# A change to a kernel

A Trainium2 kernel in Tile for eight cores. Each change is traced through the code before it is run; then its result is given, and at the end why.

## The inputs

From the reference program:

~~~python
kernel_name = 'mk_seq_postln_d1_jaxref_r8_57fcf7'
~~~

The reference program's inputs, by name, type and shape, before any split over the cores:

~~~text
L0_attn_x: bfloat16 [8, 1024, 128]
L0_attn_W_up: bfloat16 [128, 512]
L0_attn_conv_w: bfloat16 [4, 256]
L0_attn_conv_b: bfloat16 [256]
L0_attn_Wq: bfloat16 [64, 4, 4]
L0_attn_Wk: bfloat16 [64, 4, 4]
L0_attn_Wv: bfloat16 [64, 4, 4]
L0_attn_W_ig: bfloat16 [768, 4]
L0_attn_b_ig: bfloat16 [4]
L0_attn_W_fg: bfloat16 [768, 4]
L0_attn_b_fg: bfloat16 [4]
L0_attn_norm_w: bfloat16 [256]
L0_attn_skip: bfloat16 [256]
L0_attn_W_down: bfloat16 [256, 128]
L0_ffn_gate_w: bfloat16 [16, 128]
L0_ffn_ws_in: bfloat16 [128, 128]
L0_ffn_vs_in: bfloat16 [128, 128]
L0_ffn_ws_out: bfloat16 [128, 128]
L0_ffn_e_win: bfloat16 [16, 128, 64]
L0_ffn_e_vin: bfloat16 [16, 128, 64]
L0_ffn_e_wout: bfloat16 [16, 64, 128]
~~~

## The kernel

This version passes the check below.

~~~python
import contextlib
import numpy as np
import ml_dtypes
import concourse.bass as bass
import concourse.tile as tile
from concourse import mybir
BF = mybir.dt.bfloat16
F32 = mybir.dt.float32
ACT = mybir.ActivationFunctionType
ALU = mybir.AluOpType
AX = mybir.AxisListType
NEG = -1.0e30
def input_shard_spec():
    return {"L0_attn_x": (("core_a", "core_b", "hbm"), None, None)}
def _consts():
    p = np.arange(128)
    ident = np.eye(128)
    cmat = ident - (p[:, None] // 64 == p[None, :] // 64) / 64.0
    bdmask = (p[:, None] // 4 == np.arange(32)[None, :]).astype(np.float64)
    stack_i = (p[:, None] % 32 == np.arange(32)[None, :]).astype(np.float64)
    maskneg = np.where(p[:, None] > p[None, :], NEG, 0.0)
    cb = np.concatenate([ident, cmat, bdmask, stack_i, maskneg], axis=1)
    sel_g = np.zeros((128, 8, 128))
    for c in range(8):
        for m in range(2):
            for hh in range(2):
                sel_g[m * 64 + c * 4 + 2 * m + hh, c, hh * 64:hh * 64 + 64] = 1
    tri = (p[:, None] <= p[None, :]).astype(np.float64)
    z1 = np.zeros((128, 1))
    o1 = np.ones((128, 1))
    k32 = np.arange(32)
    headsel = np.zeros((128, 128))
    dmask = np.zeros((128, 16))
    headsel[:32] = (k32[:, None] % 2) == (p[None, :] // 64)
    dmask[:32] = (k32[:, None] // 2) == np.arange(16)[None, :]
    sel32 = np.zeros((128, 32))
    sel32[:32] = np.eye(32)
    nmid = -((p // 32) % 2 == 1).astype(np.float64)[:, None]
    cf = np.concatenate([ident, z1, -tri, o1, tri, headsel, dmask, sel32, nmid], axis=1)
    return cb.astype(ml_dtypes.bfloat16), cf.astype(np.float32), sel_g.reshape(128, -1).astype(ml_dtypes.bfloat16)
def kernel(tc, ins, outs):
    nc = tc.nc
    PE, V, S, G, SP = nc.tensor, nc.vector, nc.scalar, nc.gpsimd, nc.sync
    out = outs[0][:]
    I = {k[3:]: v[:] for k, v in ins.items()}
    cb_np, cf_np, cs_np = _consts()
    cb_d = nc.inline_tensor(cb_np, name="cb_table")
    cf_d = nc.inline_tensor(cf_np, name="cf_table")
    cs_d = nc.inline_tensor(cs_np, name="cs_table")
    with contextlib.ExitStack() as st:
        cp = st.enter_context(tc.tile_pool(name="cp", bufs=1))
        wp = st.enter_context(tc.tile_pool(name="wp", bufs=3))
        fp = st.enter_context(tc.tile_pool(name="fp", bufs=7))
        pp = st.enter_context(tc.psum_pool(name="pp", bufs=3))
        dp = st.enter_context(tc.tile_pool(name="dp", bufs=1, space=bass.MemoryType.DRAM))
        st.enter_context(tc.manual_schedule(engines={mybir.EngineType.PE, mybir.EngineType.Activation, mybir.EngineType.Pool}))
        def bank(dtype=F32, tag="x"):
            return pp.tile([128, 512 if dtype == F32 else 1024], dtype, tag=tag, name=tag, bufs=6 if tag == "x" else 2)
        def ct(shape, dtype, name):
            return cp.tile(shape, dtype, name=name, tag=name)
        def mm(o, l, r, start=True, stop=True, grp=False):
            PE.matmul(o, l, r, start=start, stop=stop, skip_group_check=grp)
        x_sb = ct([128, 4, 2, 128], BF, "x_sb")
        xv = I["attn_x"][0].rearrange("(q p j) d -> p q j d", q=4, p=128, j=2)
        cb = ct([128, cb_np.shape[1]], BF, "cb")
        cf = ct([128, cf_np.shape[1]], F32, "cf")
        w_up = ct([128, 512], BF, "w_up")
        cs = ct([128, 8, 128], BF, "cs")
        cw = ct([128, 1024], BF, "cw")
        convb = ct([128, 2], BF, "convb")
        w3 = ct([128, 3, 2, 4], BF, "w3")
        wg = ct([128, 6, 8], BF, "wg")
        bg = ct([1, 8], BF, "bg")
        nw = ct([128, 2], BF, "nw")
        sk = ct([128, 2], BF, "sk")
        w_dn = ct([128, 2, 128], BF, "w_dn")
        gw = ct([16, 128], BF, "gw")
        win = ct([128, 18, 64], BF, "win")
        vin = ct([128, 18, 64], BF, "vin")
        wout = ct([128, 9, 128], BF, "wout")
        S.preload_act_table_set("silu_and_others")
        ones = ct([128, 512], BF, "ones")
        V.memset(cw[:], 0.0)
        V.memset(ones[:], 1.0)
        SP.dma_start(out=x_sb[:, 0:2], in_=xv[:, 0:2])
        S.dma_start(out=cw[0:1, :], in_=I["attn_conv_w"].flatten().unsqueeze(0))
        SP.dma_start(out=w_up[:], in_=I["attn_W_up"])
        S.dma_start(out=cb[:], in_=cb_d[:])
        SP.dma_start(out=x_sb[:, 2:4], in_=xv[:, 2:4])
        for i, n in enumerate(("attn_Wq", "attn_Wk", "attn_Wv")):
            (S, SP, S)[i].dma_start(out=w3[:, i], in_=I[n].rearrange("(m g) o d -> (g o) m d", m=2))
        SP.dma_start(out=wg[:, :, 0:4], in_=I["attn_W_ig"].rearrange("(k p) h -> p k h", p=128))
        SP.dma_start(out=wg[:, :, 4:8], in_=I["attn_W_fg"].rearrange("(k p) h -> p k h", p=128))
        xTp = ct([128, 3 + 1024], BF, "xTp")
        G.memset(xTp[:, 0:3], 0.0)
        G.dma_start(out=convb[:], in_=I["attn_conv_b"].rearrange("(m p) -> p m", m=2))
        G.dma_start(out=bg[:, 0:4], in_=I["attn_b_ig"].unsqueeze(0))
        G.dma_start(out=bg[:, 4:8], in_=I["attn_b_fg"].unsqueeze(0))
        SP.dma_start(out=cf[:], in_=cf_d[:])
        SP.dma_start(out=cs[:].rearrange("p c m -> p (c m)"), in_=cs_d[:])
        G.dma_start(out=nw[:], in_=I["attn_norm_w"].rearrange("(m p) -> p m", m=2))
        G.dma_start(out=sk[:], in_=I["attn_skip"].rearrange("(m p) -> p m", m=2))
        SP.dma_start(out=w_dn[:], in_=I["attn_W_down"].rearrange("(m p) d -> p m d", m=2))
        SP.dma_start(out=gw[:], in_=I["ffn_gate_w"])
        SP.dma_start(out=win[:, 16:18], in_=I["ffn_ws_in"].rearrange("d (e h) -> d e h", e=2))
        SP.dma_start(out=vin[:, 16:18], in_=I["ffn_vs_in"].rearrange("d (e h) -> d e h", e=2))
        SP.dma_start(out=wout[:, 8], in_=I["ffn_ws_out"])
        SP.dma_start(out=win[:, 0:16], in_=I["ffn_e_win"].rearrange("e d h -> d e h"))
        SP.dma_start(out=vin[:, 0:16], in_=I["ffn_e_vin"].rearrange("e d h -> d e h"))
        SP.dma_start(out=wout[:, 0:8], in_=I["ffn_e_wout"].rearrange("(j e) h d -> (e h) j d", e=2))
        ident, cmat = cb[:, 0:128], cb[:, 128:256]
        bdmask, stack_i, maskneg = cb[:, 256:288], cb[:, 288:320], cb[:, 320:448]
        eye0_f, ntri1_f, tri_f = cf[:, 0:129], cf[:, 129:258], cf[:, 258:386]
        identf = cf[:, 0:128]
        headsel_f, dmask_f = cf[0:32, 386:514], cf[0:32, 514:530]
        sel32_f, nmid = cf[:, 530:562], cf[:, 562:563]
        v_sb = ct([128, 8, 4, 65], BF, "v_sb")
        G.memset(v_sb[:, :, :, 64:65], 1.0)
        negc = ct([128, 128], F32, "negc")
        G.memset(negc[:], NEG)
        eps5 = ct([128, 1], F32, "eps5")
        G.memset(eps5[:], 1e-5)
        mhalf = ct([128, 8], F32, "mhalf")
        G.memset(mhalf[:], -0.5)
        rA = ct([1, 2, 4, 9], F32, "rA")
        G.memset(rA[:], NEG)
        one1 = ct([1, 1], F32, "one1")
        G.memset(one1[:], 1.0)
        t = bank(tag="op")
        for _ in range(6):
            mm(t[:], ones[:, 0:128], ones[:])
        wc = ct([128, 2, 4, 128], BF, "wc")
        tw = [bank(), bank()]
        for m in range(2):
            mm(tw[m][:].rearrange("p (k c) -> p k c", k=4), ones[:, 0:128], cw[:].rearrange("p (k m c) -> p m k c", k=4, m=2)[:, m])
        for m in range(2):
            V.tensor_tensor(wc[:, m], tw[m][:].rearrange("p (k c) -> p k c", k=4),
                            w_up[:, m * 128:(m + 1) * 128].unsqueeze(1).to_broadcast([128, 4, 128]), ALU.mult)
        def xtr(h):
            t = bank(BF)
            for q in range(2):
                for j in range(2):
                    PE.transpose(t[:, (q * 2 + j) * 128:(q * 2 + j + 1) * 128], x_sb[:, 2 * h + q, j, :], ident)
            S.copy(
                xTp[:, 3 + h * 512:3 + (h + 1) * 512].rearrange("d (q p j) -> d q p j", q=2, j=2),
                t[:, 0:512].rearrange("d (q j p) -> d q p j", q=2, j=2),
            )
        xT = xTp[:, 3:3 + 1024]
        szT = ct([128, 2, 1024], BF, "szT")
        xaT = ct([128, 2, 1024], BF, "xaT")
        bT = ct([128, 2, 1024], BF, "bT")
        def zproj(h):
            hs = slice(h * 512, (h + 1) * 512)
            for m in range(2):
                t = bank()
                mm(t[:], w_up[:, 256 + m * 128:256 + (m + 1) * 128], xT[:, hs])
                S.activation(szT[:, m, hs], t[:], ACT.Silu)
        def conv(h, m):
            t = bank()
            for i in range(4):
                mm(t[:], wc[:, m, i], xTp[:, h * 512 + i:h * 512 + i + 512], i == 0, i == 3)
            hs = slice(h * 512, (h + 1) * 512)
            S.activation(xaT[:, m, hs], t[:], ACT.Silu, bias=convb[:, m:m + 1])
        bd = ct([128, 6, 32, 4], BF, "bd")
        def BD(i, m):
            return bd[:, i * 2 + m].rearrange("p g d -> p (g d)")
        xtr(0)
        G.tensor_tensor(
            bd[:],
            w3[:].rearrange("p a m d -> p (a m) d").unsqueeze(2).to_broadcast([128, 6, 32, 4]),
            bdmask.unsqueeze(1).unsqueeze(3).to_broadcast([128, 6, 32, 4]),
            ALU.mult,
        )
        xtr(1)
        conv(0, 0)
        conv(0, 1)
        zproj(0)
        asb = ct([128, 2, 128], BF, "asb")
        mvt = ct([128, 2, 128], BF, "mvt")
        wgx = ct([128, 2, 8], BF, "wgx")
        wgv = ct([128, 2, 8], BF, "wgv")
        wupT = ct([128, 2, 128], BF, "wupT")
        wuv = ct([128, 264], BF, "wuv")
        tb = bank(BF)
        for m in range(2):
            PE.transpose(tb[:, m * 128:(m + 1) * 128], w_up[:, m * 128:(m + 1) * 128], ident)
        V.tensor_copy(wupT[:].rearrange("p m c -> p (m c)"), tb[:, 0:256])
        conv(1, 0)
        tf, tg = bank(), bank()
        for m in range(2):
            mm(tf[:, m * 128:(m + 1) * 128], BD(2, m), cmat)
            mm(tf[:, 256 + m * 128:256 + (m + 1) * 128], BD(0, m), BD(1, m))
        for m in range(2):
            mm(tg[:, 16 + m * 8:24 + m * 8], BD(2, m), wg[:, 4 + m, :])
        for m in range(2):
            mm(tg[:, m * 8:8 + m * 8], BD(0, m), wg[:, m, :], True, False)
            mm(tg[:, m * 8:8 + m * 8], BD(1, m), wg[:, 2 + m, :], False, True)
        V.tensor_copy(wgv[:].rearrange("p m c -> p (m c)"), tg[:, 16:32])
        V.tensor_copy(mvt[:].rearrange("p m c -> p (m c)"), tf[:, 0:256])
        V.tensor_copy(wgx[:].rearrange("p m c -> p (m c)"), tg[:, 0:16])
        V.tensor_scalar(asb[:].rearrange("p m c -> p (m c)"), tf[:, 256:512], 0.125, None, ALU.mult)
        zproj(1)
        conv(1, 1)
        t = bank()
        for m in range(2):
            mm(t[:, 256:264], wupT[:, m], wgv[:, m], m == 0, m == 1)
        for m in range(2):
            mm(t[:, m * 128:(m + 1) * 128], wupT[:, m], mvt[:, m])
        V.tensor_copy(wuv[:], t[:, 0:264])
        kt = ct([128, 8, 256], BF, "kt")
        def ktrans(cq):
            t = bank(BF)
            for ci in range(4):
                c = cq * 4 + ci
                for m in range(2):
                    PE.transpose(t[:, (ci * 2 + m) * 128:(ci * 2 + m + 1) * 128], xaT[:, m, c * 128:(c + 1) * 128], ident)
            V.tensor_copy(kt[:, 4 * cq:4 * cq + 4].rearrange("p c k -> p (c k)"), t[:, 0:1024])
        wds = ct([128, 2, 2, 128], BF, "wds")
        rx = ct([128, 144], BF, "rx")
        rw = ct([128, 4, 144], BF, "rw")
        sumg = ct([128, 16], F32, "sumg")
        wdT = ct([128, 4, 128], BF, "wdT")
        for a, wgt in ((0, nw), (1, sk)):
            for m in range(2):
                G.tensor_scalar(wds[:, a, m], w_dn[:, m], wgt[:, m:m + 1], None, ALU.mult)
        G.tensor_copy(rx[:, 0:128], ident)
        G.tensor_copy(rw[:, :, 0:128], wds[:].rearrange("p a m c -> p (a m) c"))
        def router_weights():
            tb = bank(BF)
            PE.transpose(tb[:, 512:528], gw[:], ident[0:16, 0:16])
            for a in range(2):
                for m in range(2):
                    k = (a * 2 + m) * 128
                    PE.transpose(tb[:, k:k + 128], wds[:, a, m], ident)
            V.tensor_scalar(rx[:, 128:144], tb[:, 512:528], -0.5, None, ALU.mult)
            V.tensor_copy(wdT[:].rearrange("p m c -> p (m c)"), tb[:, 0:512])
            t = bank()
            mm(t[:, 64:80], ones[:, 0:128], rx[:, 128:144])
            for k in range(4):
                mm(t[:, k * 16:(k + 1) * 16], wdT[:, k], rx[:, 128:144])
            V.tensor_copy(rw[:, :, 128:144], t[:, 0:64].rearrange("p (m e) -> p m e", m=4))
            V.tensor_copy(sumg[:], t[:, 64:80])
        ktrans(0)
        G.tensor_tensor(bT[:, 0], xaT[:, 0], szT[:, 0], ALU.mult)
        gp = bank()
        gpc = gp[:, 0:64].rearrange("p (t c h) -> p c t h", t=2, c=8)
        mm(gpc, ones[0:1, 0:128], bg[:].rearrange("o (t h) -> o t h", t=2).unsqueeze(1).to_broadcast([1, 8, 2, 4]), True, False, True)
        for c in range(8):
            mm(gpc[:, c], xT[:, c * 128:(c + 1) * 128], wuv[:, 256:264], False, False, True)
        for m in range(2):
            for c in range(8):
                mm(gpc[:, c], xaT[:, m, c * 128:(c + 1) * 128], wgx[:, m], False, m == 1 and c == 7, True)
        gv = gp[:, 0:64].rearrange("p (t k) -> p t k", t=2)
        S.preload_act_table_set("natural_log_exp_and_others")
        ig4 = ct([128, 4, 32], F32, "ig4")
        ex = ct([128, 32], F32, "ex")
        S.activation(ex[:], gv[:, 1], ACT.Abs)
        V.tensor_copy(ig4[:], gv[:, 0].unsqueeze(1).to_broadcast([128, 4, 32]))
        S.activation(ex[:], ex[:], ACT.Exp, scale=-1.0)
        S.activation(ex[:], ex[:], ACT.Ln, bias=1.0)
        lf4 = ct([128, 4, 32], F32, "lf4")
        V.scalar_tensor_tensor(
            lf4[:], gv[:, 1].unsqueeze(1).to_broadcast([128, 4, 32]), 0.0,
            ex[:].unsqueeze(1).to_broadcast([128, 4, 32]), ALU.min, ALU.subtract)
        lf4f = lf4[:].rearrange("p r k -> p (r k)")
        ig4f = ig4[:].rearrange("p r k -> p (r k)")
        qT = ct([128, 2, 1024], BF, "qT")
        def vproj(cp_):
            t = bank()
            for ci in range(2):
                c = cp_ * 2 + ci
                mm(t[:, ci * 256:(ci + 1) * 256], xT[:, c * 128:(c + 1) * 128], wuv[:, 0:256])
            S.copy(v_sb[:, 2 * cp_:2 * cp_ + 2, :, 0:64].rearrange("p c h d -> p (c h) d"),
                   t[:].rearrange("p (k d) -> p k d", d=64))
        def qproj(h, m):
            t = bank()
            hs = slice(h * 512, (h + 1) * 512)
            mm(t[:], asb[:, m], xaT[:, m, hs])
            S.copy(qT[:, m, hs], t[:])
        router_weights()
        qproj(0, 0)
        qproj(0, 1)
        alb = bank(tag="op")
        mm(alb[:, 0:129], ig4f, eye0_f, True, False)
        mm(alb[:, 0:129], lf4f, ntri1_f, False, True)
        alT = ct([128, 129], F32, "alT")
        V.tensor_copy(alT[:], alb[:, 0:129])
        cm = ct([128, 128], F32, "cm")
        V.tensor_tensor_scan(cm[:], alT[:, 0:128], negc[:], NEG, ALU.max, ALU.max)
        bb = bank(tag="op")
        mm(bb[:, 0:128], lf4f, tri_f)
        vproj(0)
        vproj(1)
        rp = bank()
        mm(rp[0:1, 32:64], alT[:, 128:129], sel32_f)
        mm(rp[0:1, 0:32], cm[:, 127:128], sel32_f)
        V.tensor_copy(
            rA[:, :, :, 1:9].rearrange("o t h c -> o t c h"),
            rp[0:1, 0:64].rearrange("o (t c h) -> o t c h", t=2, c=8),
        )
        prow = ct([1, 4, 9], F32, "prow")
        V.tensor_tensor_scan(
            prow[:].rearrange("o h c -> o (h c)"),
            rA[:, 0].rearrange("o h c -> o (h c)"),
            rA[:, 1].rearrange("o h c -> o (h c)"), NEG, ALU.max, ALU.add)
        prep = ct([1, 4, 8, 4], F32, "prep")
        V.tensor_copy(prep[:], prow[:, :, 0:8].rearrange("o h c -> o c h").unsqueeze(1).to_broadcast([1, 4, 8, 4]))
        qproj(1, 0)
        qproj(1, 1)
        rq = bank()
        mm(rq[:, 0:1], prep[:].rearrange("o r c h -> o (r c h)"), one1[:])
        pc = ct([128, 1], F32, "pc")
        V.tensor_copy(pc[:], rq[:, 0:1])
        nml = ct([128, 128], F32, "nml")
        V.tensor_scalar(nml[:], cm[:], pc[:, 0:1], -1.0, ALU.max, ALU.mult)
        mhi = ct([128, 128], BF, "mhi")
        V.tensor_copy(mhi[:], nml[:])
        mst = ct([128, 128], BF, "mst")
        V.scalar_tensor_tensor(mst[:], mhi[:], nmid, nml[:], ALU.mult, ALU.add)
        ec = ct([128, 2], F32, "ec")
        V.tensor_scalar(ec[:, 0:1], cm[:, 127:128], pc[:, 0:1], -1.0, ALU.max, ALU.mult)
        ahi = ct([128, 128], BF, "ahi")
        ast = ct([128, 128], BF, "ast")
        G.tensor_copy(ahi[:], alT[:, 0:128])
        amd = ct([128, 128], F32, "amd")
        G.tensor_scalar(amd[:], ahi[:], nmid, None, ALU.mult)
        G.tensor_tensor(ast[:], amd[:], alT[:, 0:128], ALU.add)
        md = ct([32, 128], F32, "md")
        V.tensor_tensor(md[:], nml[0:32], bb[0:32, 0:128], ALU.subtract)
        we = ct([32, 2, 128], F32, "we")
        S.activation(we[:, 0], alT[0:32, 0:128], ACT.Exp, bias=ec[0:32, 0:1])
        S.activation(ec[:, 1:2], pc[:], ACT.Exp, bias=ec[:, 0:1])
        S.activation(we[:, 1], md[:], ACT.Exp)
        dk = ct([32, 16], F32, "dk")
        V.tensor_scalar(dk[:], dmask_f, ec[0:32, 1:2], None, ALU.mult)
        D = ct([128, 4, 2, 512], BF, "D")
        dps = {}
        def decay_a(i):
            t = dps[i] = [bank(), bank()]
            for r in range(2):
                mm(t[r][:].rearrange("p (k s) -> p k s", s=128), ident,
                   maskneg.unsqueeze(1).to_broadcast([128, 4, 128]), True, False, True)
            for r in range(2):
                rows = slice(r * 64, r * 64 + 64)
                sel = stack_i[rows, i * 8:(i + 1) * 8].rearrange("p (k r) -> p k r", r=2)[:, :, r:r + 1]
                mm(t[r][:].rearrange("p (k s) -> p k s", s=128), ast[rows, :], sel.to_broadcast([64, 4, 128]), False, False, True)
        def decay_b(i):
            t = dps[i]
            for k in range(4):
                for r in range(2):
                    rows = slice(r * 64, r * 64 + 64)
                    kk = i * 8 + 2 * k + r
                    mm(t[r][:, k * 128:(k + 1) * 128], stack_i[rows, kk:kk + 1].to_broadcast([64, 128]), mst[rows, :], False, k == 3, True)
            for r in range(2):
                S.activation(D[:, i, r], t[r][:], ACT.Exp)
        P = ct([128, 4, 2, 2, 2, 128], BF, "P")
        def scores(i):
            t = [bank(), bank()]
            for ci in range(2):
                c = i * 2 + ci
                for hp in range(2):
                    for r in range(2):
                        rows = slice(r * 64, r * 64 + 64)
                        o = (ci * 2 + hp) * 128
                        mm(t[r][:, o:o + 128], xaT[rows, hp, c * 128:(c + 1) * 128], qT[rows, hp, c * 128:(c + 1) * 128])
            for r in range(2):
                V.tensor_tensor(P[:, i, r].rearrange("p c h s -> p (c h s)"), t[r][:], D[:, i, r], ALU.mult)
        qs = ct([128, 2, 1024], BF, "qs")
        gst = ct([128, 128], BF, "gst")
        def inter_scale(h):
            t = [bank(), bank()]
            for ci in range(4):
                for m in range(2):
                    rows = slice(m * 64, m * 64 + 64)
                    mm(t[m][:, ci * 128:(ci + 1) * 128], cs[rows, h * 4 + ci], gst[rows, :])
            for m in range(2):
                if h == 0:
                    V.tensor_tensor(qs[:, m, h * 512:(h + 1) * 512], qT[:, m, h * 512:(h + 1) * 512], t[m][:], ALU.mult)
                else:
                    gb = wp.tile([128, 512], BF, name="gb")
                    S.copy(gb[:], t[m][:])
                    G.tensor_tensor(qs[:, m, h * 512:(h + 1) * 512], qT[:, m, h * 512:(h + 1) * 512], gb[:], ALU.mult)
        decay_a(0)
        decay_b(0)
        S.activation(gst[:], nml[:], ACT.Exp, bias=pc[:, 0:1])
        wt = bank()
        for i in range(2):
            PE.transpose(wt[:, i * 32:(i + 1) * 32], we[:, i], identf[0:32, 0:32])
        mm(wt[:, 64:80], headsel_f, dk[:])
        wte = ct([128, 80], F32, "wte")
        V.tensor_copy(wte[:], wt[:, 0:80])
        V.tensor_scalar(wte[:, 32:64], wte[:, 32:64], 1.0e12, None, ALU.min)
        w_tok, emd_tok, dec = wte[:, 0:32], wte[:, 32:64], wte[:, 64:80]
        wv = ct([128, 7, 4, 65], BF, "wv")
        def wvmul(e, c0, c1):
            e.tensor_tensor(wv[:, c0:c1].rearrange("p c h d -> p (c h) d"), v_sb[:, c0:c1].rearrange("p c h d -> p (c h) d"),
                            w_tok[:, c0 * 4:c1 * 4].unsqueeze(2).to_broadcast([128, (c1 - c0) * 4, 65]), ALU.mult)
        wvmul(G, 0, 1)
        wvmul(G, 1, 3)
        s_sb = ct([128, 7, 2, 65], BF, "s_sb")
        def state(c0, c1):
            t = bank(tag="op")
            for c in range(c0, c1):
                o = (c - c0) * 130
                for m in range(2):
                    for r in range(2):
                        mm(t[r * 64:r * 64 + 64, o + m * 65:o + m * 65 + 65], kt[:, c, (2 * m + r) * 64:(2 * m + r + 1) * 64], wv[:, c, 2 * m + r])
            n = c1 - c0
            if c0 >= 4:
                ub = wp.tile([128, 3, 2, 65], F32, name="ub")
                S.copy(ub[:, 0:n].rearrange("p c m d -> p (c m d)"), t[:, 0:n * 130])
                for c in range(c0, c1):
                    sd = wp.tile([128, 2, 65], F32, name="sd")
                    G.tensor_tensor(sd[:], s_sb[:, c - 1], dec[:, c * 2:c * 2 + 2].unsqueeze(2).to_broadcast([128, 2, 65]), ALU.mult)
                    G.tensor_tensor(s_sb[:, c], sd[:], ub[:, c - c0], ALU.add)
                return
            for c in range(c0, c1):
                o = (c - c0) * 130
                for m in range(2):
                    src = t[:, o + m * 65:o + m * 65 + 65]
                    if c == 0:
                        V.tensor_copy(s_sb[:, c, m], src)
                    else:
                        V.scalar_tensor_tensor(s_sb[:, c, m], s_sb[:, c - 1, m], dec[:, c * 2 + m:c * 2 + m + 1], src, ALU.mult, ALU.add)
        hA = ct([128, 2, 1024], BF, "hA")
        x1T = ct([128, 8, 128], BF, "x1T")
        cT_d = dp.tile([16, 1024], BF, name="cT_d")
        cbs = ct([128, 8, 1024], BF, "cbs")
        stt = {}
        def numer(i):
            t = [bank(), bank()]
            for ci in range(2):
                c = i * 2 + ci
                for hp in range(2):
                    for r in range(2):
                        rows = slice(r * 64, r * 64 + 64)
                        if c > 0:
                            o = (ci * 2 + hp) * 65
                            mm(t[r][:, o:o + 65], qs[rows, hp, c * 128:(c + 1) * 128], s_sb[rows, c - 1, hp],
                               c == max(1, 2 * i) and hp == 0, False, True)
            sq = wp.tile([128, 2, 4, 64], F32, name="sq")
            wn = wp.tile([128, 2, 4], F32, name="wn")
            em = emd_tok[:, i * 8:(i + 1) * 8].rearrange("p (c m r) -> p r c m", c=2, m=2)
            nvs = []
            for r in range(2):
                for ci in range(2):
                    c = i * 2 + ci
                    for hp in range(2):
                        o = (ci * 2 + hp) * 65
                        mm(t[r][:, o:o + 65], P[:, i, r, ci, hp], v_sb[:, c, 2 * hp + r], False, ci == 1 and hp == 1, True)
                nv = t[r][:, 0:260].rearrange("p (k d) -> p k d", d=65)
                nvs.append(nv)
                S.activation(sq[:, r], nv[:, :, 0:64], ACT.Square)
                qn = nv[:, :, 64].rearrange("p (c m) -> p c m", c=2)
                wr = wn[:, r].rearrange("p (c m) -> p c m", c=2)
                V.scalar_tensor_tensor(wr, qn, -1.0, em[:, r], ALU.mult, ALU.max)
                V.tensor_tensor(wr, qn, wr, ALU.max)
            ss = wp.tile([128, 8], F32, name="ss")
            V.tensor_reduce(ss[:], sq[:].rearrange("p c h d -> p (c h) d"), AX.X, ALU.add)
            w1 = wp.tile([128, 8], F32, name="w1")
            V.tensor_scalar(w1[:], wn[:].rearrange("p r k -> p (r k)"), 1e-6, 1e-3, ALU.add, ALU.mult)
            V.tensor_tensor(w1[:], w1[:], w1[:], ALU.mult)
            V.scalar_tensor_tensor(w1[:], ss[:], 1.0 / 64, w1[:], ALU.mult, ALU.add)
            stt[i] = (w1, nvs)
        def numer_b(i, pool=False):
            w1, nvs = stt[i]
            rs = wp.tile([128, 2, 4, 1], F32, name="rs")
            rsf = rs[:].rearrange("p r k o -> p (r k o)")
            if pool:
                G.tensor_tensor(rsf, w1[:], mhalf[:], ALU.pow)
            else:
                S.activation(rsf, w1[:], ACT.Ln)
                S.activation(rsf, rsf, ACT.Exp, scale=-0.5)
            hn = wp.tile([128, 2, 2, 2, 64], BF, name="hn")
            V.tensor_tensor(hn[:, :, :, 0].rearrange("p c m d -> p (c m) d"), nvs[0][:, :, 0:64], rs[:, 0].to_broadcast([128, 4, 64]), ALU.mult)
            V.tensor_tensor(hn[:, 1, :, 1], nvs[1][:, 2:4, 0:64], rs[:, 1, 2:4].to_broadcast([128, 2, 64]), ALU.mult)
            for k in range(2):
                S.activation(hn[:, k // 2, k % 2, 1], nvs[1][:, k, 0:64], ACT.Copy, scale=rs[:, 1, k])
            stt[i] = hn
        def gate_out(i):
            hn = stt[i]
            t = bank(BF)
            for m in range(2):
                for ci in range(2):
                    PE.transpose(t[:, (m * 2 + ci) * 128:(m * 2 + ci + 1) * 128], hn[:, ci, m].rearrange("p r d -> p (r d)"), ident)
            tok = slice(i * 256, (i + 1) * 256)
            V.tensor_tensor(hA[:, :, tok], t[:, 0:512].rearrange("p (m s) -> p m s", m=2), szT[:, :, tok], ALU.mult)
        yps = {}
        def yproj_a(i):
            yp = yps[i] = bank(tag="op")
            for j in range(2):
                sl = slice(i * 256 + j, (i + 1) * 256, 2)
                o = yp[:, j * 144:(j + 1) * 144]
                mm(o, xT[:, sl], rx[:], j == 0, False, True)
                for m in range(2):
                    mm(o, bT[:, m, sl], rw[:, 2 + m], False, False, True)
        def yproj(i):
            yp = yps[i]
            for j in range(2):
                sl = slice(i * 256 + j, (i + 1) * 256, 2)
                o = yp[:, j * 144:(j + 1) * 144]
                for m in range(2):
                    mm(o, hA[:, m, sl], rw[:, m], False, m == 1 and j == 1, True)
            st6 = wp.tile([128, 2, 6], F32, name="st6")
            mv = wp.tile([128, 2, 2], F32, name="mv")
            rstd = wp.tile([128, 2], F32, name="rstd")
            nb = wp.tile([128, 2], F32, name="nb")
            x1 = wp.tile([128, 2, 128], BF, name="x1")
            for j in range(2):
                V.bn_stats(st6[:, j], yp[:, j * 144:j * 144 + 128])
                V.bn_aggr(mv[:, j], st6[:, j])
            stt[i] = (yp, mv, rstd, nb, x1)
        def ln1(i):
            yp, mv, rstd, nb, x1 = stt[i]
            G.tensor_scalar(rstd[:], mv[:, :, 1], 1e-5, None, ALU.add)
            G.tensor_tensor(rstd[:], rstd[:], mhalf[:, 0:2], ALU.pow)
            g = wp.tile([128, 2, 16], F32, name="g")
            for j in range(2):
                V.scalar_tensor_tensor(g[:, j], sumg[:], mv[:, j, 0:1], yp[:, j * 144 + 128:(j + 1) * 144], ALU.mult, ALU.subtract)
            V.scalar_tensor_tensor(nb[:], mv[:, :, 0], -1.0, rstd[:], ALU.mult, ALU.mult)
            for j in range(2):
                S.activation(g[:, j], g[:, j], ACT.Tanh, scale=rstd[:, j:j + 1])
            for j in range(2):
                S.activation(x1[:, j], yp[:, j * 144:j * 144 + 128], ACT.Identity, bias=nb[:, j:j + 1], scale=rstd[:, j:j + 1])
            stt[i] = (x1, g)
        def router(i):
            x1, g = stt[i]
            top = wp.tile([128, 2, 8], F32, name="top")
            cu = wp.tile([128, 2, 16], F32, name="cu")
            sm = wp.tile([128, 2], F32, name="sm")
            comb = wp.tile([128, 2, 16], BF, name="comb")
            V.tensor_scalar(g[:], g[:], 1.0, 1e-30, ALU.add, ALU.max)
            for j in range(2):
                V.max(top[:, j], g[:, j])
                V.scalar_tensor_tensor(cu[:, j], g[:, j], top[:, j, 3:4], g[:, j], ALU.is_ge, ALU.mult, accum_out=sm[:, j:j + 1])
            V.reciprocal(sm[:], sm[:])
            V.tensor_tensor(comb[:], cu[:], sm[:].unsqueeze(2).to_broadcast([128, 2, 16]), ALU.mult)
            stt[i] = (x1, comb)
        def x1_out(i):
            x1 = stt[i][0]
            t = bank(BF)
            for j in range(2):
                PE.transpose(t[:, j * 128:(j + 1) * 128], x1[:, j], ident)
            S.copy(x1T[:, 2 * i:2 * i + 2].rearrange("d t p -> d (t p)"), t[:, 0:256])
        def comb_out(i):
            x1, comb = stt[i]
            t = bank(BF)
            for j in range(2):
                PE.transpose(t[0:16, j * 128:(j + 1) * 128], comb[:, j], ident)
            cT = wp.tile([16, 256], BF, name="cT")
            S.copy(cT[:], t[0:16, 0:256])
            tok = slice(i * 256, (i + 1) * 256)
            SP.dma_start(out=cT_d[:, tok], in_=cT[:])
            for hh in range(2):
                SP.dma_start(out=cbs[hh * 64:(hh + 1) * 64, :, tok],
                             in_=cT_d[:, tok].rearrange("(j e) t -> e j t", e=2)[hh].partition_broadcast(64))
        scores(0)
        decay_a(1)
        decay_b(1)
        inter_scale(0)
        scores(1)
        state(0, 1)
        ktrans(1)
        vproj(2)
        vproj(3)
        wvmul(G, 3, 5)
        numer(0)
        wvmul(G, 5, 7)
        G.tensor_tensor(bT[:, 1], xaT[:, 1], szT[:, 1], ALU.mult)
        state(1, 4)
        decay_a(2)
        decay_b(2)
        decay_a(3)
        decay_b(3)
        inter_scale(1)
        numer_b(0)
        scores(2)
        numer(1)
        state(4, 7)
        yproj_a(0)
        gate_out(0)
        yproj(0)
        numer_b(1)
        S.preload_act_table_set("silu_and_others")
        scores(3)
        numer(2)
        ln1(0)
        yproj_a(1)
        gate_out(1)
        router(0)
        yproj(1)
        x1_out(0)
        numer_b(2, True)
        comb_out(0)
        numer(3)
        ln1(1)
        yproj_a(2)
        gate_out(2)
        router(1)
        yproj(2)
        x1_out(1)
        numer_b(3, True)
        comb_out(1)
        every = ct([128, 8, 1024], BF, "every")
        ov = out.rearrange("b (q p j) d -> p b q (j d)", q=4, j=2)
        order = [8, 0, 1, 2, 3, 4, 5, 6, 7]
        ops, us = {}, {}
        def ffn_second(h, i):
            j = order[i]
            for tt in range(4):
                mm(ops[h][:, tt * 128:(tt + 1) * 128], us[h, i][:, tt * 128:(tt + 1) * 128], wout[:, j], False, i == 8 and tt == 3, True)
        def ffn_step(h, i, lag=4, pool=()):
            j = order[i]
            xh = x1T[:, 4 * h:4 * h + 4].rearrange("d t p -> d (t p)")
            if i == 0:
                ops[h] = bank(tag="op")
                for tt in range(4):
                    mm(ops[h][:, tt * 128:(tt + 1) * 128], x1T[:, 4 * h + tt], ident, tt == 0, False, True)
            hp, vp = bank()[:], bank()[:]
            mm(hp, win[:, 2 * j:2 * j + 2].rearrange("d e h -> d (e h)"), xh)
            mm(vp, vin[:, 2 * j:2 * j + 2].rearrange("d e h -> d (e h)"), xh)
            s = fp.tile([128, 512], BF, name="s")
            u = fp.tile([128, 512], BF, name="u")
            S.activation(s[:], hp, ACT.Silu)
            V.tensor_tensor(u[:], s[:], vp, ALU.mult)
            if j < 8:
                u2 = fp.tile([128, 512], BF, name="u2")
                (G if i in pool else V).tensor_tensor(u2[:], u[:], cbs[:, j, h * 512:(h + 1) * 512], ALU.mult)
                u = u2
            us[h, i] = u
            if i >= lag:
                ffn_second(h, i - lag)
        def ffn_end(h, lag, fast):
            for k in range(9 - lag, 9):
                ffn_second(h, k)
            op = ops[h]
            mv = wp.tile([128, 4, 2], F32, name="mvb")
            rstd = wp.tile([128, 4], F32, name="rstdb")
            fin = wp.tile([128, 512], BF, name="fin")
            for q in range(2):
                st6 = wp.tile([128, 2, 6], F32, name="st6b")
                qs_ = slice(2 * q, 2 * q + 2)
                for tt in range(2):
                    V.bn_stats(st6[:, tt], op[:, (q * 2 + tt) * 128:(q * 2 + tt + 1) * 128])
                    V.bn_aggr(mv[:, 2 * q + tt], st6[:, tt])
                if fast:
                    if q == 0:
                        S.preload_act_table_set("natural_log_exp_and_others")
                    S.activation(rstd[:, qs_], mv[:, qs_, 1], ACT.Ln, bias=eps5[:, 0:1])
                    S.activation(rstd[:, qs_], rstd[:, qs_], ACT.Exp, scale=-0.5)
                else:
                    G.tensor_scalar(rstd[:, qs_], mv[:, qs_, 1], 1e-5, None, ALU.add)
                    G.tensor_tensor(rstd[:, qs_], rstd[:, qs_], mhalf[:, 0:2], ALU.pow)
            for tt in range(4):
                V.tensor_scalar(fin[:, tt * 128:(tt + 1) * 128], op[:, tt * 128:(tt + 1) * 128], mv[:, tt, 0:1], rstd[:, tt:tt + 1], ALU.subtract, ALU.mult)
            for q in range(2):
                qq = 2 * h + q
                ev = every[:, :, qq * 256:(qq + 1) * 256]
                inc = cc.remote_dma_broadcast_einops(ev, fin[:, q * 256:(q + 1) * 256], remote_sem=cc.sems[qq], repeat="R p f -> S p R f")
                cc.wait_inc(cc.sems[qq], inc, acquire=[ev])
                SP.dma_start(out=ov[:, :, qq], in_=ev)
        with tc.collective(replica_groups=[list(range(8))], shared_outs=[every[:]], sems=4) as cc:
            ffn_step(0, 0)
            ffn_step(0, 1)
            yproj_a(3)
            gate_out(3)
            ln1(2)
            ffn_step(0, 2)
            yproj(3)
            x1_out(2)
            router(2)
            ffn_step(0, 3)
            ln1(3)
            comb_out(2)
            ffn_step(0, 4)
            x1_out(3)
            router(3)
            ffn_step(0, 5)
            ffn_step(0, 6, pool=(6,))
            comb_out(3)
            ffn_step(0, 7)
            ffn_step(0, 8)
            ffn_step(1, 0)
            ffn_step(1, 1, pool=(1,))
            ffn_end(0, 4, False)
            for i in range(2, 9):
                ffn_step(1, i, pool=(2, 4, 6))
            ffn_end(1, 4, True)
~~~

## The check

Each version is built for the chip and then run in the instruction-level simulator with its race detector on. The run must end, and the outputs must be finite and agree with the reference within bounds. A version can fail by a data race, a semaphore race, a deadlock, NaN or inf, wrong values, a read of memory that it has not written, or a refusal by the build. The simulator fills memory that was never written with NaN and refuses most reads of bytes that still belong to an earlier tile. Tile gives a tile its slot at its first write; tiles of one tag take their slots in the order in which the code first writes them, while other ready work may be reordered; a deadlock over slots is found when the kernel is built.

## Change 1, to the kernel above

~~~diff
--- before.py
+++ after.py
@@ -462,15 +462,12 @@
             V.tensor_tensor(w1[:], w1[:], w1[:], ALU.mult)
             V.scalar_tensor_tensor(w1[:], ss[:], 1.0 / 64, w1[:], ALU.mult, ALU.add)
             stt[i] = (w1, nvs)
-        def numer_b(i, pool=False):
+        def numer_b(i):
             w1, nvs = stt[i]
             rs = wp.tile([128, 2, 4, 1], F32, name="rs")
             rsf = rs[:].rearrange("p r k o -> p (r k o)")
-            if pool:
-                G.tensor_tensor(rsf, w1[:], mhalf[:], ALU.pow)
-            else:
-                S.activation(rsf, w1[:], ACT.Ln)
-                S.activation(rsf, rsf, ACT.Exp, scale=-0.5)
+            S.activation(rsf, w1[:], ACT.Ln)
+            S.activation(rsf, rsf, ACT.Exp, scale=-0.5)
             hn = wp.tile([128, 2, 2, 2, 64], BF, name="hn")
             V.tensor_tensor(hn[:, :, :, 0].rearrange("p c m d -> p (c m) d"), nvs[0][:, :, 0:64], rs[:, 0].to_broadcast([128, 4, 64]), ALU.mult)
             V.tensor_tensor(hn[:, 1, :, 1], nvs[1][:, 2:4, 0:64], rs[:, 1, 2:4].to_broadcast([128, 2, 64]), ALU.mult)
@@ -510,26 +507,38 @@
                 V.bn_stats(st6[:, j], yp[:, j * 144:j * 144 + 128])
                 V.bn_aggr(mv[:, j], st6[:, j])
             stt[i] = (yp, mv, rstd, nb, x1)
-        def ln1(i):
+        def ln1(i, tanh=False):
             yp, mv, rstd, nb, x1 = stt[i]
-            G.tensor_scalar(rstd[:], mv[:, :, 1], 1e-5, None, ALU.add)
-            G.tensor_tensor(rstd[:], rstd[:], mhalf[:, 0:2], ALU.pow)
+            if tanh:
+                G.tensor_scalar(rstd[:], mv[:, :, 1], 1e-5, None, ALU.add)
+                G.tensor_tensor(rstd[:], rstd[:], mhalf[:, 0:2], ALU.pow)
+            else:
+                S.activation(rstd[:], mv[:, :, 1], ACT.Ln, bias=eps5[:, 0:1])
+                S.activation(rstd[:], rstd[:], ACT.Exp, scale=-0.5)
+            V.scalar_tensor_tensor(nb[:], mv[:, :, 0], -1.0, rstd[:], ALU.mult, ALU.mult)
+            for j in range(2):
+                S.activation(x1[:, j], yp[:, j * 144:j * 144 + 128], ACT.Identity, bias=nb[:, j:j + 1], scale=rstd[:, j:j + 1])
             g = wp.tile([128, 2, 16], F32, name="g")
             for j in range(2):
                 V.scalar_tensor_tensor(g[:, j], sumg[:], mv[:, j, 0:1], yp[:, j * 144 + 128:(j + 1) * 144], ALU.mult, ALU.subtract)
-            V.scalar_tensor_tensor(nb[:], mv[:, :, 0], -1.0, rstd[:], ALU.mult, ALU.mult)
-            for j in range(2):
-                S.activation(g[:, j], g[:, j], ACT.Tanh, scale=rstd[:, j:j + 1])
-            for j in range(2):
-                S.activation(x1[:, j], yp[:, j * 144:j * 144 + 128], ACT.Identity, bias=nb[:, j:j + 1], scale=rstd[:, j:j + 1])
-            stt[i] = (x1, g)
-        def router(i):
-            x1, g = stt[i]
+            if not tanh:
+                rm = wp.tile([128, 2], F32, name="rm")
+                V.tensor_scalar(rm[:], rstd[:], -2.0, None, ALU.mult)
+                rstd = rm
+            stt[i] = (x1, g, rstd)
+        def router(i, tanh=False):
+            x1, g, rstd = stt[i]
+            for j in range(2):
+                S.activation(g[:, j], g[:, j], ACT.Tanh if tanh else ACT.Exp, scale=rstd[:, j:j + 1])
+            if tanh:
+                V.tensor_scalar(g[:], g[:], 1.0, 1e-30, ALU.add, ALU.max)
+            else:
+                V.tensor_scalar(g[:], g[:], 1.0, None, ALU.add)
+                V.reciprocal(g[:], g[:])
             top = wp.tile([128, 2, 8], F32, name="top")
             cu = wp.tile([128, 2, 16], F32, name="cu")
             sm = wp.tile([128, 2], F32, name="sm")
             comb = wp.tile([128, 2, 16], BF, name="comb")
-            V.tensor_scalar(g[:], g[:], 1.0, 1e-30, ALU.add, ALU.max)
             for j in range(2):
                 V.max(top[:, j], g[:, j])
                 V.scalar_tensor_tensor(cu[:, j], g[:, j], top[:, j, 3:4], g[:, j], ALU.is_ge, ALU.mult, accum_out=sm[:, j:j + 1])
@@ -581,26 +590,25 @@
         gate_out(0)
         yproj(0)
         numer_b(1)
-        S.preload_act_table_set("silu_and_others")
         scores(3)
         numer(2)
+        yproj_a(1)
         ln1(0)
-        yproj_a(1)
         gate_out(1)
-        router(0)
+        numer(3)
+        numer_b(2)
         yproj(1)
         x1_out(0)
-        numer_b(2, True)
-        comb_out(0)
-        numer(3)
-        ln1(1)
+        router(0)
         yproj_a(2)
         gate_out(2)
+        ln1(1)
+        numer_b(3)
+        yproj(2)
         router(1)
-        yproj(2)
+        S.preload_act_table_set("silu_and_others")
         x1_out(1)
-        numer_b(3, True)
-        comb_out(1)
+        comb_out(0)
         every = ct([128, 8, 1024], BF, "every")
         ov = out.rearrange("b (q p j) d -> p b q (j d)", q=4, j=2)
         order = [8, 0, 1, 2, 3, 4, 5, 6, 7]
@@ -612,7 +620,7 @@
         def ffn_step(h, i, lag=4, pool=()):
             j = order[i]
             xh = x1T[:, 4 * h:4 * h + 4].rearrange("d t p -> d (t p)")
-            if i == 0:
+            if i == 3:
                 ops[h] = bank(tag="op")
                 for tt in range(4):
                     mm(ops[h][:, tt * 128:(tt + 1) * 128], x1T[:, 4 * h + tt], ident, tt == 0, False, True)
@@ -660,24 +668,25 @@
                 cc.wait_inc(cc.sems[qq], inc, acquire=[ev])
                 SP.dma_start(out=ov[:, :, qq], in_=ev)
         with tc.collective(replica_groups=[list(range(8))], shared_outs=[every[:]], sems=4) as cc:
-            ffn_step(0, 0)
-            ffn_step(0, 1)
             yproj_a(3)
             gate_out(3)
-            ln1(2)
+            ffn_step(0, 0)
+            ln1(2, True)
+            yproj(3)
+            comb_out(1)
+            ffn_step(0, 1)
+            x1_out(2)
+            router(2, True)
             ffn_step(0, 2)
-            yproj(3)
-            x1_out(2)
-            router(2)
+            ln1(3, True)
             ffn_step(0, 3)
-            ln1(3)
+            x1_out(3)
+            router(3, True)
             comb_out(2)
             ffn_step(0, 4)
-            x1_out(3)
-            router(3)
             ffn_step(0, 5)
+            comb_out(3)
             ffn_step(0, 6, pool=(6,))
-            comb_out(3)
             ffn_step(0, 7)
             ffn_step(0, 8)
             ffn_step(1, 0)
~~~

### Trace

1. The diff in order.
- `numer_b`: loses `pool`. Every call now uses Ln then Exp on S for `rs`.
- `ln1(i, tanh=False)`: with `tanh`, G computes `rstd` as before. Otherwise S computes it with `eps5`. `x1` is written before `g`, the Tanh leaves, and a new wp tag `rm` holds `-2*rstd`. `stt[i]` becomes a triple.
- `router(i, tanh=False)`: takes over the activation of `g` (Tanh or Exp). The Exp path adds 1 and takes the reciprocal.
- Middle schedule: `yproj_a(1)`, `numer(3)`, `numer_b(2)`, `router(0)`, `ln1(1)`, `comb_out(0)` move, and the silu preload goes after `router(1)`.
- `ffn_step`: the `ops[h]` bank is taken at `i == 3`.
- Collective body: reordered, with `comb_out(1)` now inside.

2. `numer_b` operands. `S.activation(rsf, w1[:], ACT.Ln)` was already the path for i = 0 and 1. Can `w1` for i = 2, 3 leave the useful range of Ln? `emd_tok` is clamped at 1.0e12, scaled by 1e-3 and squared, so that term is near 1e18. The floor is (1e-6·1e-3)², or 1e-18. Both are positive and finite, and Exp with scale -0.5 gives about 1e-9 to 1e9. This closes on the clamp line and the `1e-6` addend.

3. Activation tables. Does any function run with the wrong set active? From `natural_log_exp_and_others` onward come Exp, Ln, Square, Copy and Identity, up to `router(1)`, whose call is Exp. The Trainium skill's ScalarE page says cheap functions such as copy and identity appear in every set, and that the named set has exp and ln together. After the moved `silu_and_others` preload come copies, Silu, `ln1(2, True)` and `ln1(3, True)` (Identity only) and Tanh in `router(2, True)` and `router(3, True)`. The old kernel also ran Tanh after that preload. The final Ln and Exp come after their own preload in `ffn_end(1, 4, True)`. The sets agree.

4. The new gate arithmetic. `rx[:, 128:144]` is -0.5 times the gate weights, and `sumg` carries the same -0.5. So `g = sumg*mean - yp` is +0.5 times the centred logit before `rstd`. The Tanh path gives 1 + tanh(l/2) = 2·sigmoid(l). In the other path the scale is `rm = -2*rstd`, so Exp gives exp(-l), and `V.reciprocal` of 1 + exp(-l) gives sigmoid(l). Is the missing factor 2 harmful? `cu` is divided by its own sum `sm`, so a common factor cancels, and order is kept for `is_ge` against `top[:, j, 3:4]`. Overflow needs l below about -88, which normalised inputs with ordinary gate weights do not reach. The dropped 1e-30 clamp matters only for exact zeros. Finding: equal values.

5. Names and first writes. `rstd` on the Exp path is written by `S.activation(rstd[:], mv[:, :, 1], ACT.Ln, bias=eps5[:, 0:1])`. `mv[:, j]` comes from `bn_aggr` in `yproj(i)`, and `eps5` from `G.memset(eps5[:], 1e-5)` near the start. `rm` is written by V before S reads it as scale. `nb` needs `rstd`, and its line follows in both branches. All operands are SBUF float32 except `yp`, a PSUM tile read by S and V, which is legal; G touches only `mv`, `rstd` and `mhalf`.

6. The `stt` slots through their states. For i = 0: `yproj(0)` leaves the five-tuple, `ln1(0)` the triple, `x1_out(0)` reads element 0, `router(0)` leaves `(x1, comb)`, and `comb_out(0)` unpacks two. For i = 1: `ln1(1)`, `router(1)`, `x1_out(1)`, then `comb_out(1)` in the collective. For i = 2: `numer(2)`, `numer_b(2)`, `gate_out(2)`, `yproj(2)`, `ln1(2, True)`, `x1_out(2)`, `router(2, True)`, `comb_out(2)`. For i = 3: `numer(3)`, `numer_b(3)`, `gate_out(3)`, `yproj(3)`, `ln1(3, True)`, `x1_out(3)`, `router(3, True)`, `comb_out(3)`. No unpacking mismatch.

7. Tag `op`, two banks. Order from the states: state(4,7), yp0, yp1, yp2, yp3, ops0, ops1. yp1 needs state(4,7) read, which is its `S.copy(ub...)`, earlier. yp2 needs the last reads of yp0, in `ln1(0)`, earlier. yp3 needs yp1 read by `ln1(1)`, before the collective. ops0 at `ffn_step(0, 3)` needs yp2 read by `ln1(2, True)`, two steps earlier. ops1 at `ffn_step(1, 3)` needs yp3 read by `ln1(3, True)`. Had ops0 stayed at step 0, it would wait on `ln1(2, True)`, which follows; the move to 3 removes that. The first `ffn_second` is at i = 4, so the `tt == 0` start precedes every accumulation.

8. Tag `x`, six banks. Number from scores(2): s2 = 0,1; n1 = 2,3; g0 = 4; s3 = 5,6; n2 = 7,8; g1 = 9; n3 = 10,11; x1_out(0) = 12; gate_out(2) = 13; x1_out(1) = 14; comb_out(0) = 15; gate_out(3) = 16; ffn(0,0) = 17,18. Now `numer(3)` precedes `numer_b(2)`, so four numerator banks are live at once. Does that starve? Of the tiles before them, only 7 and 8 are read later; the others, such as 4 and 5, read by `hA` multiply and the `P` multiply, have their last reads earlier. At 13 and 14, 7 and 8 are released by `numer_b(2)`, earlier. At 16 and 17, 10 and 11 are released by `numer_b(3)`, earlier. Every wait points backward.

9. Tag pool `wp`, three slots. `w1` of 3 waits for `numer_b(0)`; `hn` of 3 for `gate_out(0)`; `mv` of 3 for `ln1(0)`. `x1` of 3, written in `ln1(3, True)`, waits for `x1_out(0)`. `g` of 3 waits for `router(0)`; `comb` of 3 for `comb_out(0)`, just before the collective; `rstd` of 3 for `rm` of 0. `rm` itself has only two tiles. All releases are earlier in code, so manual PE, S and G order meets no cycle. `rm` adds a few bytes.

10. Consumers of `cbs` and `x1T`. `ffn_step(0, 0)` has j = 8, so it skips `cbs`. `ffn_step(0, 1)` reads columns 0..511, written by `comb_out(0)` and `comb_out(1)`, both before it. `ffn_step(1, 1)` reads 512..1023, written after `comb_out(2)` and `comb_out(3)`, both during half 0. `xh` for h = 0 needs `x1_out(0)` and `x1_out(1)`, both before the collective; h = 1 needs 2 and 3, both before `ffn_step(1, 0)`.

11. Hazards and the collective. V and S both read one `yp` bank in `ln1`. The PSUM page of the Trainium skill counts even read against read as a collision, but both go through the same tile, so the tile tracking orders them by bank. `cT_d` accesses are disjoint column ranges per i and are tracked through the same DRAM tile. The broadcast, semaphores and `wait_inc` lines are untouched; only local work moved around them.

12. Weighing. No fault stands. The riskiest new access is the `ops[0]` bank taken over from yp2, closed by `ln1(2, True)` standing before `ffn_step(0, 3)`. Next is the Exp gate form, closed by the normalising `sm`. The forecast is that the version passes.

Verdict before the run: it passes the check (chance of passing: 88 in 100).

### Result

The version passed the check.

## Why change 1 passed

A near version deadlocked:

~~~text
concourse.bass_interp.DeadlockException: Deadlock detected!
Tile op_954 (needed by I-955, InstMatmult from kernel.py::62) is waiting for a slot of tag 'op' (without tag= or offset=, a tile's tag is its name) of pool 'pp' (bufs=2); all of that tag's slots are held by op_866, op_941.
If the tiles on a line above must be live at the same time, raise bufs= for their tag or give some of them another tag.
Core 0, ins I-956, InstMatmult from kernel.py::62 deadlocked waiting for instruction I-955, InstMatmult from kernel.py::62 to start in instruction I-956
[cut]
~~~

From that version to this one:

~~~diff
--- before.py
+++ after.py
@@ -621,5 +621,5 @@
             j = order[i]
             xh = x1T[:, 4 * h:4 * h + 4].rearrange("d t p -> d (t p)")
-            if i == 0:
+            if i == 3:
                 ops[h] = bank(tag="op")
                 for tt in range(4):
~~~

The easiest place to break was the `op` tag, which the message gives two slots. `yproj_a(2)`, before the collective, and `yproj_a(3)`, first in its body, hold both when `ffn_step(0, 0)` is reached, so in the near version `ops[0]` needs the bank of `yproj_a(2)`. That bank's last reads are in `ln1(2, True)`, among them the Identity activations on S.

S and PE keep code order here, because `tc.manual_schedule` names both. In the near version `if i == 0:` put the `ops[0]` matmuls into `ffn_step(0, 0)`, ahead of the `hp` and `vp` matmuls. The Silu of that step waits for `hp`, and `ln1(2, True)` stands behind that Silu on S. So PE waits for S and S waits for PE.

The message fits: `op_954` waits for a slot of tag `op`, held by `op_866` and `op_941`, which are likely the banks of `yproj_a(2)` and `yproj_a(3)`.

With `if i == 3:` the first write of `ops[0]` comes after `ln1(2, True)` and `ln1(3, True)`, so the last reads of both old banks stand ahead of it in the code. `ops[1]` then takes the other bank. The first `ffn_second` runs at `i >= lag`, with lag 4, so the accumulation still starts in time.

The rule that tiles of one tag take slots in first-write order comes from the stated check; the cycle follows from the code. A run on a chip was not shown.

The trace in hindsight. Step 7 decided it: it names the `op` bank of `yproj_a(2)` and says the wait would fall on `ln1(2, True)`, "which follows", had `ops[0]` stayed at step 0. The near version's message bears that out, though the step did not spell out the Silu link on S.

Step 1's list of moved calls is incomplete: the diff also moves `numer_b(3)` and `yproj(2)`.

Step 3 is false where it lists "Exp, Ln, Square, Copy and Identity": `ACT.Abs` also runs after that preload.

Step 5 is false in "All operands are SBUF float32 except `yp`": `x1` is a BF tile.

Step 4 leaned on a guess, "ordinary gate weights", since the input values are not printed. The pass shows that the outputs agreed for the test's inputs only.

To carry over. When a reordering moves the first write of a PSUM tile under a tag with few slots, find the last reader of the tile whose slot it takes, and check that this reader does not stand, on an engine kept in code order, behind work that needs the stalled engine's later instructions.
